# A change to a kernel

A Trainium2 kernel in raw Bass. Each change is traced through the code before it is run; then its result is given, and at the end why.

## The inputs

The reference program's inputs, by name, type and shape:

~~~text
x: float32 [625, 1024]
src: int32 [10625]
dst: int32 [10625]
edge_type_8: int32 [10625]
edge_weight: float32 [10625]
L0_gnn_W: float32 [1024, 1024]
L0_mix_Wq: float32 [1024, 1024]
L0_mix_Wk: float32 [1024, 1024]
L0_mix_Wv: float32 [1024, 1024]
L0_mix_proj: float32 [1024, 256]
L0_ffn_router_w: float32 [1024, 16]
L0_ffn_router_b: float32 [16]
L0_ffn_w_gate: float32 [16, 1024, 1408]
L0_ffn_w_up: float32 [16, 1024, 1408]
L0_ffn_w_down: float32 [16, 1408, 1024]
L0_ffn_sw_gate: float32 [1024, 1408]
L0_ffn_sw_up: float32 [1024, 1408]
L0_ffn_sw_down: float32 [1408, 1024]
L1_gnn_weight: float32 [8, 1024, 1024]
L1_gnn_root: float32 [1024, 1024]
L1_gnn_bias: float32 [1024]
L1_gnn_w_gate: float32 [2048, 1024]
L1_gnn_b_gate: float32 [1024]
L1_mix_Wqkv: float32 [1024, 3072]
L1_mix_bqkv: float32 [3072]
L1_mix_Wout: float32 [1024, 1024]
L1_mix_bout: float32 [1024]
L1_mix_omega: float32 [64, 256]
L1_ffn_w_router: float32 [1024, 8]
L1_ffn_w1: float32 [8, 1024, 64]
L1_ffn_w3: float32 [8, 1024, 64]
L1_ffn_w2: float32 [8, 64, 1024]
L1_ffn_ws1: float32 [1024, 64]
L1_ffn_ws3: float32 [1024, 64]
L1_ffn_ws2: float32 [64, 1024]
~~~

## The kernel

This version passes the check below. Parts that the changes do not touch are left out, as marked.

~~~python
import concourse.bass as bass
from concourse import mybir
ALU = mybir.AluOpType
ACT = mybir.ActivationFunctionType
F32 = mybir.dt.float32
F32R = mybir.dt.float32r
BF16 = mybir.dt.bfloat16
I32 = mybir.dt.int32
U32 = mybir.dt.uint32
U16 = mybir.dt.uint16
I16 = mybir.dt.int16
AX = mybir.AxisListType.X
N, D, T, TP = 625, 1024, 5, 125
# ... lines 14 to 22 left out
FB = F0 // 128
# ... lines 24 to 34 left out
    def up(self, *keys):
        self.n += self.step
        for k in keys:
            self.at[k] = self.n
        return self.sem, self.step
# ... lines 40 to 50 left out
    def wait_ge(self, sig, *key):
        v = sig.n if not key else sig.at.get(key[0], 0) if self.counting else sig.at[key[0]]
        if v > self.had.get(sig.name, 0):
            self.e.wait_ge(sig.sem, v)
            self.had[sig.name] = v
class Banks:
    def __init__(self, nc):
        self.ps = nc.alloc_psum_tensor("ps", [128, 8, 512], F32)
        self.emptied = [Sig(nc, f"bank{b}_emptied") for b in range(8)]
        self.begin()
    def begin(self):
        self.next, self.held, self.group, self.need, self.outs = 0, set(), {}, {}, {}
        self.last = [None] * 8
# ... lines 64 to 71 left out
    def take(self, key, n=1, wide=1):
# ... lines 73 to 83 left out
        self.need[key] = [[self.last[b + j] for j in range(wide) if self.last[b + j]] for b in got]
        for i, b in enumerate(got):
            for j in range(wide):
                self.last[b + j] = (self.emptied[b], ("all", key, i))
        self.group[key] = got
        return got
    def before(self, key, i=None):
        return self.need[key][i] if i is not None else [x for y in self.need[key] for x in y]
# ... lines 92 to 94 left out
    def done(self, key, i=0, tag=None):
        return self.emptied[self.group[key][i]], (key, i, tag)
# ... lines 97 to 110 left out
class Weights:
# ... lines 112 to 117 left out
        self.add(keys[0], src, n, region, with_it=keys[1:])
        self.add(keys[1], src, n, region, part=1)
# ... lines 120 to 135 left out
    def place(self, raws, rings):
        self.place_loads(raws[1], rings[1])
        for r in (0, 2, 3):
            mine = [c for c in self.all if c.region == r]
            was, held, slot, i = {}, {}, 0, 0
            for c in mine:
                if c.raw is None:
# ... lines 143 to 154 left out
    def due(self, key, done, ahead=None):
# ... lines 156 to 184 left out
def tt(e, out, x, y, op):
    return e.tensor_tensor(out, x, y, op)
def ts(e, out, x, s1, s2, op0, op1=None):
    return e.tensor_scalar(out, x, s1, s2, op0) if op1 is None else e.tensor_scalar(out, x, s1, s2, op0, op1)
def stt(e, out, x, s, y, op0, op1):
    return e.scalar_tensor_tensor(out=out, in0=x, scalar=s, in1=y, op0=op0, op1=op1)
# ... lines 191 to 196 left out
class Program:
    def __init__(self, nc, a, out):
# ... lines 199 to 208 left out
        self.ps = Banks(nc)
        self.sigs = {}
        self.units = []
        self.width = {f0: 3 if f0 + 3 == FB else 2 for f0 in range(0, FB - 1, 2)}
        for f0, n in self.width.items():
            for f in range(f0, f0 + n):
                self.units += [("gate", f0, f), ("up", f0, f)]
            self.units += [("down", f0, h) for h in range(2)]
# ... lines 217 to 221 left out
    def memory(self, nc):
# ... lines 223 to 320 left out
        pair("heT", R3 + 12544, FB * C0)
# ... lines 322 to 329 left out
        for i in range(7):
            at(f"yg{i}", R3 + i * 4096 if i < 6 else R1, 1024)
# ... lines 332 to 426 left out
        for n in ("vs", "sl", "pos", "wi", "sd", "sg_", "sdp"):
# ... lines 428 to 433 left out
    def s(self, name):
        if name not in self.sigs:
            self.sigs[name] = Sig(self.nc, name)
        return self.sigs[name]
    def landed(self, name):
        name = "landed_" + RAWS.get(name, name)
        if name not in self.sigs:
            self.sigs[name] = Sig(self.nc, name, 16)
        return self.sigs[name]
    def weights(self):
# ... lines 444 to 462 left out
        def unit(i, region):
            kind, f0, z = self.units[i]
# ... lines 465 to 468 left out
            else:
                for i in range(0, self.width[f0], 2):
                    n = min(2, self.width[f0] - i)
                    W.add(("swd", f0, z, i // 2), a["swd"][z][:, (f0 + i) * 512:(f0 + i + n) * 512], n * 512, region)
# ... lines 473 to 477 left out
        def downs(e):
            for i in range(FB // 2):
                W.add_two([("wd", e, 2 * i), ("wd", e, 2 * i + 1)], a["wd"][e, i], 1024, 1)
            W.add(("wd", e, FB - 1), a["wd_last"][e], 1024, 1)
# ... lines 482 to 530 left out
        for program in (self.tensor, self.scalar, self.vector, self.gpsimd, self.sync):
# ... lines 532 to 663 left out
    def a_high(self, q, key, ahead=None):
        for c in self.W.due(key, self.split, ahead):
            q.wait_ge(self.landed(c.raw), c.key)
            self.a_place(q, c)
            q.e.activation(c.hi, c.at, ACT.Copy).then_inc(*self.s("high").up(c.key))
# ... lines 669 to 721 left out
                c = slice(k * 128, (k + 1) * 128)
                ins = mm3(q.e, [outs[keys[1]][i]], (hi[:, c], lo[:, c]), [self.Tk(k)[i]], k == 0, k == KD - 1)
            if i:
                ins.then_inc(*self.s("product").up(keys[1]))
            else:
                for t in range(3, T):
                    self.t_turn_norm(q, L, t)
    def t_trn(self, q, key, name="T"):
        outs = self.t_pair(q, key)
        hi, lo = self.t_chunk(q, key)
        for k in range(KD):
            c = slice(k * 128, (k + 1) * 128)
            ins = mm3(q.e, outs, (hi[:, c], lo[:, c]), self.Tk(k, name), k == 0, k == KD - 1)
        ins.then_inc(*self.s("product").up(key))
    def t_by_block(self, q, name, h, nk, lhs, more=()):
        group = (name, *more, h)
        bs = self.ps.take(group, T)
        keys = [(name, *more, h, i) for i in range((nk + 1) // 2)]
        parts = [self.t_chunk(q, key) for key in keys]
        for t in range(T):
            for emptied in self.ps.before(group, t):
                q.wait_ge(*emptied)
            for k in range(nk):
                c = slice(k % 2 * 512, (k % 2 + 1) * 512)
                ins = mm3(q.e, [self.ps.one(bs[t], TP)], lhs(k, t), [tuple(z[:, c] for z in parts[k // 2])], k == 0, k == nk - 1)
            ins.then_inc(*self.s("product").up((*group, "t", t), *keys))
    def t_nat(self, q, name, h, nk, lhs, ready=None, more=(), slot=None, last=None):
        group = (name, *more, h)
        if slot:
            self.ps.held, self.ps.next = set(range(8)) - set(self.slot_banks), self.slot_banks[0]
        bs = self.ps.take(group, T)
        if slot is not None:
            self.ps.held, self.slot_banks = set(bs), bs
        for i in range((nk + 1) // 2):
            key = (name, *more, h, i)
            if last and i == 3:
                last()
            hi, lo = self.t_chunk(q, key)
            n = min(2, nk - 2 * i)
            steps = [(j, t) for j in range(n) for t in range(T)] if (nk < KD or i < 3) and not (name == "rel" and h == i == 0) else [(j, t) for t in range(T) for j in range(n)]
            for at, (j, t) in enumerate(steps):
                k = 2 * i + j
                if ready:
                    q.wait_ge(*ready(k, t))
                if k == 0:
                    for emptied in self.ps.before(group, t):
                        q.wait_ge(*emptied)
                c = slice(j * 512, (j + 1) * 512)
                ins = mm3(q.e, [self.ps.one(bs[t], TP)], lhs(k, t), [(hi[:, c], lo[:, c])], k == 0, k == nk - 1)
                if k == nk - 1:
                    ins.then_inc(*self.s("product").up((*group, "t", t), key))
                elif at == len(steps) - 1:
                    ins.then_inc(*self.s("product").up(key))
                if slot is not None:
                    self.t_sum(q, slot + 10 * i + at)
        self.ps.held = set()
    def v_add_x1(self, q, group, h, t):
        c = slice(t * D + h * 512, t * D + (h + 1) * 512)
        q.wait_ge(self.s("product"), (*group, "t", t))
        q.wait_ge(*self.xd)
# ... lines 782 to 794 stand in the diff
                self.v_stats(q, stats, t, h)
                self.v_aggregate(q, t)
                if t == 2:
                    self.v_variance(q, stats, 0, 3)
        self.xd = self.ps.done(group, T - 1)
    def v_stats(self, q, L, t, c):
        o = self.m["st"][0:TP, t * 12 + c * 6:t * 12 + c * 6 + 6]
        i = self.m["x"][0:TP, t * D + c * 512:t * D + (c + 1) * 512]
        q.e.bn_stats(o, i).then_inc(*self.s("stats").up((L, t, c)))
        self.stats_at = (L, t, c)
    def v_aggregate(self, q, t):
        q.wait_ge(self.s("stats"), self.stats_at)
        q.e.bn_aggr(self.m["mv"][0:TP, 2 * t:2 * t + 2], self.m["st"][0:TP, t * 12:(t + 1) * 12]).then_inc(*self.s("deviation").up())
    def t_features(self, q):
        self.t_count(q, "weighted", T, self.m["wssc"])
        self.ps.held = set(self.ps.take("Wk", 4))
        for o in range(KD):
            for t in {6: (0,), 7: (1,)}.get(o, ()):
                q.wait_ge(self.landed("cst_all"), 0)
                self.t_turn_norm(q, 0, t)
            self.t_feature(q, "Wk", o)
        for t in range(2, T):
            self.t_turn_norm(q, 0, t)
        self.ps.held = set()
    def t_feature(self, q, n, o):
        e, m, ps = q.e, self.m, self.ps
        bs = ps.group[n]
        if o == 0:
            for emptied in ps.before(n):
                q.wait_ge(*emptied)
            for i in range(2):
                q.wait_ge(*self.low(("proj", i)))
        hi, lo = self.t_chunk(q, (n, o))
        for k in range(KD):
            R = [(m["proj_h"][:, k * 256:(k + 1) * 256], m["proj_l"][:, k * 256:(k + 1) * 256])]
            c = slice(k * 128, (k + 1) * 128)
            ins = mm3(e, [ps.one(bs[o // 2], 128, (o % 2) * 256, 256)], (hi[:, c], lo[:, c]), R, k == 0, k == KD - 1)
        ins.then_inc(*self.s("product").up((n, o)))
    def t_count(self, q, name, nb, scan):
        e, m, ps = q.e, self.m, self.ps
        tot = scan[0:TP, EC - 1:nb * EC:EC]
        b, = ps.take(("counts", name), 1)
        for emptied in ps.before(("counts", name)):
            q.wait_ge(*emptied)
        q.wait_ge(self.s("sorted"), (name, "scan"))
        q.wait_ge(self.s("sorted"), "trib")
        mm(e, ps.one(b, TP, 0, nb), m["trib"][0:TP, 0:TP], tot, True, True)
        mm(e, ps.one(b, TP, 64, nb), m["oneb"][0:TP, 0:TP], tot, True, True).then_inc(*self.s("sort_sums").up(name))
    def a_keep(self, q, n, name, pieces=range(4)):
        for i in pieces:
            q.wait_ge(self.s("product"), (n, 2 * i + 1 if n == "Wk" else KD - 1))
            c = slice(i * 512, (i + 1) * 512)
            q.e.activation(self.m[name + "_h"][:, c], self.ps.one(self.ps.group[n][i]), ACT.Copy).then_inc(*self.ps.out(n, i, "high"))
    def v_keep(self, q, n, name, pieces=range(4)):
        for i in pieces:
            c = slice(i * 512, (i + 1) * 512)
            q.wait_ge(*self.ps.done(n, i, "high"))
            lo_of(q.e, self.m[name + "_l"][:, c], self.ps.one(self.ps.group[n][i]), self.m[name + "_h"][:, c]).then_inc(*self.ps.out(n, i, "low"))
    def a_features(self, q):
        q.wait_ge(self.s("row_of_zeros"), 0)
# ... lines 855 to 876 left out
    def v_features(self, q):
# ... lines 878 to 891 left out
        for j in range(2, T):
            q.wait_ge(S)
            stt(e, blk, srcf, float(TP * j), blk, ALU.is_ge, ALU.add).then_inc(*S.up("blk"))
        dat = m["dat"][0:TP, :].rearrange("p (c f) -> p c f", f=4)
        q.wait_ge(S)
        stt(e, dat[:, :, 0], blk, -float(TP), srcf, ALU.mult, ALU.add)
# ... lines 898 to 914 left out
        for t in range(T):
            q.wait_ge(self.landed(f"x{t}"), 0)
            for c in range(2):
                self.v_stats(q, 0, t, c)
# ... lines 919 to 921 left out
        self.xd = self.s("stats"), self.stats_at
# ... lines 923 to 934 left out
        e, m, ps, S = q.e, self.m, self.ps, self.s("sorted")
# ... lines 936 to 938 left out
        before, total = ps.one(b, TP, 0, nb), ps.one(b, TP, 64, nb)
# ... lines 940 to 966 left out
    def v_groups(self, q, end, at, off, unit, key):
# ... lines 968 to 972 left out
        for b in range(1, T - 1):
            q.wait_ge(S)
            stt(e, at, iota, end[:, b:b + 1], at, ALU.is_ge, ALU.add).then_inc(*S.up())
# ... lines 976 to 990 left out
    def v_index(self, q, pos, tmp, nch, idx, key):
# ... lines 992 to 998 left out
        stt(e, pos, tmp, -128.0, pos, ALU.mult, ALU.add).then_inc(*S.up())
        q.wait_ge(S)
        stt(e, pos, pos, float(nch), tmp, ALU.mult, ALU.add).then_inc(*S.up())
        q.wait_ge(S)
        e.tensor_copy(idx, pos).then_inc(*S.up(key))
    def v_sort(self, q, step):
# ... lines 1005 to 1007 left out
        if step == 0:
# ... lines 1009 to 1011 left out
            for j in range(2, T):
                q.wait_ge(S)
                stt(e, blk, dstf, float(TP * j), blk, ALU.is_ge, ALU.add).then_inc(*S.up())
# ... lines 1015 to 1017 left out
        if step == 2:
            stt(e, dat[:, :, 0], typf, float(N), srcf, ALU.mult, ALU.add).then_inc(*S.up())
            stt(e, dat[:, :, 1], blk, -float(TP), dstf, ALU.mult, ALU.add).then_inc(*S.up())
# ... lines 1021 to 1069 left out
        e, ps = q.e, self.ps
# ... lines 1071 to 1082 left out
    def a_norm(self, q, L, t):
# ... lines 1084 to 1086 left out
        q.e.activation(rows(self.m["nat_h"][0:TP, :], T)[:, t, :], self.layernorm_of(L)[0][t], ACT.Copy).then_inc(*self.s("norm_high").up((L, t)))
    def a_normalize(self, q, L, t):
        m = self.m
        q.wait_ge(self.s("deviation"), (L, "shift", 3 if L and t > 2 else 0))
        q.e.activation(self.layernorm_of(L)[0][t], rows(self.x, T)[:, t, :], ACT.Identity, bias=m["shift"][0:TP, t:t + 1],
                       scale=m["nrm"][0:TP, t:t + 1]).then_inc(*self.s("normalized").up((L, t)))
# ... lines 1093 to 1117 left out
    def a_turned_norm(self, q, L, t):
        ps = self.ps
# ... lines 1120 to 1122 left out
        for j in range(2):
            src = ps.one(ps.group["ln", L, t][j], 128, 0, 4 * TP).rearrange("p (k n) -> p k n", k=4)
            q.e.activation(Th[:, 4 * j:4 * j + 4, t * TP:(t + 1) * TP], src, ACT.Copy).then_inc(*ps.out(("ln", L, t), j, "high"))
# ... lines 1126 to 1129 left out
    def v_deviation(self, q, L, a, b):
        e, m = q.e, self.m
        S = self.s("deviation")
        r0, r1, r2, rs, shift = (m[n][0:TP, a:b] for n in ("r0", "r1", "r2", "nrm", "shift"))
        q.wait_ge(self.s("root"), (L, a))
        e.reciprocal(r2, r1).then_inc(*S.up())
        q.wait_ge(S)
        tt(e, r1, r2, r2, ALU.mult).then_inc(*S.up())
        q.wait_ge(S)
        tt(e, r1, r1, r0, ALU.mult).then_inc(*S.up())
        q.wait_ge(S)
        ts(e, r1, r1, -0.5, 1.5, ALU.mult, ALU.add).then_inc(*S.up())
        q.wait_ge(S)
        tt(e, rs, r2, r1, ALU.mult).then_inc(*S.up())
        q.wait_ge(S)
        stt(e, shift, m["mv"][0:TP, 2 * a:2 * b:2], -1.0, rs, ALU.mult, ALU.mult).then_inc(*S.up((L, "shift", a)))
# ... lines 1146 to 1161 left out
    def v_layernorm0(self, q):
        self.v_variance(q, 0, 0, T)
        self.v_deviation(q, 0, 0, T)
# ... lines 1165 to 1173 left out
    def v_layernorm(self, q, L):
# ... lines 1175 to 1178 left out
        self.v_deviation(q, L, 3, T)
# ... lines 1180 to 1192 left out
        m, ps = self.m, self.ps
# ... lines 1194 to 1204 left out
    def t_mix0(self, q):
        e, m, ps = q.e, self.m, self.ps
# ... lines 1207 to 1239 left out
        self.t_nat(q, "W0", 0, KD, self.Tt, last=lambda: self.t_count(q, "related", T, m["ssc"]))
# ... lines 1241 to 1264 left out
        m, ps = self.m, self.ps
# ... lines 1266 to 1284 left out
    def a_elu_high(self, q, piece):
        group, h, _, x0, x1, hi, _ = piece
        q.wait_ge(*self.ps.done(group, 0, h))
        q.e.activation(hi, x1, ACT.Copy).then_inc(*self.s("elu_high").up((*group, h)))
    def a_mix0(self, q):
        e, m, ps = q.e, self.m, self.ps
# ... lines 1291 to 1298 left out
        for k in range(KD):
            q.wait_ge(self.s("mix0_sums"), ("xk", k))
            e.activation(m["xk_h"][:, k * 256:(k + 1) * 256], ps.one(ps.group["xk", k][0], 128, 0, 256), ACT.Copy).then_inc(*ps.out(("xk", k), 0, "high"))
        for piece in pieces[T:]:
            self.a_elu(q, piece)
        for h in range(2):
            for i in range(4):
                self.a_high(q, ("W0", h, i))
            for t in range(T):
                q.wait_ge(self.s("product"), ("W0", h, "t", t))
                e.activation(self.spread(h, t)[0], ps.one(ps.group["W0", h][t], TP), ACT.Copy).then_inc(*ps.out(("W0", h), t, "high"))
        for k in range(KD):
            self.a_high(q, ("WvT", k))
        for i in range(4):
            q.wait_ge(self.s("product"), ("WvT", KD - 1))
            e.activation(m["kv0_h"][:, i * 512:(i + 1) * 512], ps.one(ps.group["kv"][i]), ACT.Copy).then_inc(*ps.out("kv", i, "high"))
# ... lines 1315 to 1338 left out
    def v_elu_sum(self, q, piece):
        e, ps = q.e, self.ps
# ... lines 1341 to 1343 left out
        stt(e, x1, src(), 0.0, x1, ALU.max, ALU.add).then_inc(*ps.out(group, 0, h))
# ... lines 1345 to 1348 left out
        e, m, ps = q.e, self.m, self.ps
# ... lines 1350 to 1396 left out
    def v_num(self, q, h, t):
# ... lines 1398 to 1401 left out
        stt(q.e, self.x[:, c], self.ps.one(self.ps.group[key][0], TP), self.m["nrm"][0:TP, t:t + 1], self.x[:, c], ALU.mult, ALU.add).then_inc(*self.ps.out(key))
        self.xd = self.ps.done(key)
    def t_adjacency(self, q):
        e, m, ps = q.e, self.m, self.ps
# ... lines 1406 to 1419 left out
    def a_adjacency(self, q):
        e, m, ps = q.e, self.m, self.ps
        for c in range(NW):
# ... lines 1423 to 1429 left out
            e.activation(lh, lc, ACT.Copy, scale=m["sw_h"][:, c:c + 1].bitcast(F32)).then_inc(*self.s("sources_weighted").up(("high", c)))
            e.activation(ll, lc, ACT.Copy, scale=m["sw_l"][:, c:c + 1].bitcast(F32)).then_inc(*self.s("sources_weighted").up(("low", c)))
# ... lines 1432 to 1439 left out
        e, m, ps, regs = q.e, self.m, self.ps, self.regs
# ... lines 1441 to 1470 left out
        e, m, ps = q.e, self.m, self.ps
# ... lines 1472 to 1484 left out
    def a_spread(self, q):
        e, m = q.e, self.m
        for t in range(T):
            q.wait_ge(*self.ps.done(("weight", NG - 1)))
            e.activation(self.by_targets("aw_h", t), self.by_targets("Aw", t), ACT.Copy).then_inc(*self.s("A_high").up(t))
        self.a_high(q, ("om", 0))
        self.a_high(q, ("rw", 0))
    def v_spread(self, q):
        e, m, ps = q.e, self.m, self.ps
# ... lines 1494 to 1499 left out
        for t in range(T):
# ... lines 1501 to 1506 left out
            for h in range(2):
                c = slice(t * D + h * 512, t * D + (h + 1) * 512)
                q.wait_ge(self.s("aggregated"), ("half", t, h))
                q.wait_ge(*self.xd)
                tt(e, self.x[:, c], ps.one(ps.group["agg", t][h], TP), self.x[:, c], ALU.add).then_inc(*ps.out(("agg", t), h))
                q.wait_ge(*ps.done(("agg", t), h))
                self.v_stats(q, 1, t, h)
            self.v_aggregate(q, t)
            if t == 2:
                self.v_variance(q, 1, 0, 3)
                self.v_deviation(q, 1, 0, 3)
        self.xd = ps.done(("agg", T - 1), 1)
    def t_route(self, q, R, step):
        e, m, ps = q.e, self.m, self.ps
# ... lines 1521 to 1538 left out
        if step == 5 and R == 0:
# ... lines 1540 to 1542 left out
            q.wait_ge(self.s("routed"), (0, "chosen"))
# ... lines 1544 to 1548 left out
        if step == 5 and R == 1:
# ... lines 1550 to 1552 left out
            q.wait_ge(self.s("routed"), (1, "cwa"))
# ... lines 1554 to 1557 left out
    def a_route(self, q, R, step):
# ... lines 1559 to 1561 left out
        if step == 2:
            ne = (16, 8)[R]
            q.wait_ge(self.s("routed"), (R, "shifted"))
            q.e.activation(m["pr"][0:TP, 0:T * ne], m["lg"][0:TP, 0:T * ne], ACT.Exp).then_inc(*self.s("exp_logits").up(R))
        if step == 5 and R == 1:
            for j, n in ((0, 4 * TP), (1, TP)):
# ... lines 1568 to 1570 left out
                q.e.activation(m["cwT_h"][:, c], self.ps.one(self.ps.group["cw"][j], 128, 0, n), ACT.Copy).then_inc(*self.ps.out("cw", j, "high"))
    def v_route(self, q, R, step):
        e, m, ps, S = q.e, self.m, self.ps, self.s("routed")
# ... lines 1574 to 1628 left out
    def v_chosen(self, q):
        e, m, S = q.e, self.m, self.s("routed")
        v8 = m["v8"][0:TP, :].rearrange("p (t e) -> p t e", t=T)
        v2 = m["vs"][0:TP, :].rearrange("p (t k) -> p t k", t=T)
# ... lines 1633 to 1641 left out
    def v_places(self, q, step):
        e, m, ps, S = q.e, self.m, self.ps, self.s("routed")
# ... lines 1644 to 1653 left out
        if step == 7:
# ... lines 1655 to 1657 left out
            stt(e, r3(sg), i8k, float(C0), r3(pf), ALU.mult, ALU.add)
# ... lines 1659 to 1670 left out
            q.wait_ge(S)
            stt(e, r3(sg), i8k, float(C0), r3(pf), ALU.mult, ALU.add).then_inc(*S.up())
            q.wait_ge(S)
            e.tensor_copy(m["sgi"][0:TP, :], sg).then_inc(*S.up("from"))
            tt(e, m["vs"][0:TP, :], m["vs"][0:TP, :], wi, ALU.mult).then_inc(*S.up("share"))
        for t in {8: (0, 1), 9: (2, 3), 10: (4,)}.get(step, ()):
            c = slice(t * D, (t + 1) * D)
            q.wait_ge(*self.xd)
            q.wait_ge(*self.normalized(1, t))
            tt(e, self.x[:, c], self.x[:, c], m["xn"][0:TP, c], ALU.add).then_inc(*self.s("x_plus_xn").up(t))
            self.xd = self.s("x_plus_xn"), t
    def hid_at(self, k, j, c=slice(0, NT)):
        return self.m[f"hid2_{j}"][:, c] if k == 2 else self.m[f"hid_{j}"][:, k * NT:(k + 1) * NT][:, c]
    def hid(self, f0):
        return lambda k, t: tuple(self.hid_at(k, j, slice(t * TP, (t + 1) * TP)) for j in "hl")
    def t_unit(self, q, i):
        kind, f0, z = self.units[i]
        if kind == "gate":
            self.t_trn(q, ("swg", z))
        elif kind == "up":
            self.t_trn(q, ("swu", z))
        else:
            if i == len(self.units) - 1:
                self.t_by_block(q, "swd", z, self.width[f0], self.hid(f0), (f0,))
            else:
                self.t_nat(q, "swd", z, self.width[f0], self.hid(f0), lambda k, t: (self.s("hid_low"), f0 + k), (f0,))
    def a_unit(self, q, i):
        e, m, ps = q.e, self.m, self.ps
        kind, f0, z = self.units[i]
        if kind == "gate":
            self.a_high(q, ("swg", z))
            q.wait_ge(self.s("product"), ("swg", z))
            if z:
                q.wait_ge(*ps.done(("swu", z - 1)))
            e.activation(two(m["sg"]), ps.two(ps.group["swg", z][0]), ACT.Silu).then_inc(*ps.out(("swg", z)))
        elif kind == "up":
            self.a_high(q, ("swu", z))
            q.wait_ge(*ps.done(("swu", z)))
            if f0:
                q.wait_ge(self.s("product"), ("swd", f0 - 2, 1, 0))
            e.activation(self.hid_at(z - f0, "h"), m["hf"], ACT.Copy).then_inc(*self.s("hid_high").up(z))
        else:
            for j in range((self.width[f0] + 1) // 2):
                self.a_high(q, ("swd", f0, z, j))
    def v_unit(self, q, i):
        e, m, ps = q.e, self.m, self.ps
        kind, f0, z = self.units[i]
        if kind == "gate":
            self.v_low(q, ("swg", z))
        elif kind == "up":
            self.v_low(q, ("swu", z))
            q.wait_ge(self.s("product"), ("swu", z))
            q.wait_ge(*ps.done(("swg", z)))
            if z:
                q.wait_ge(self.s("hid_high"), z - 1)
                q.wait_ge(self.s("hid_low"), z - 1)
            tt(e, two(m["hf"]), ps.two(ps.group["swu", z][0]), two(m["sg"]), ALU.mult).then_inc(*ps.out(("swu", z)))
            q.wait_ge(self.s("hid_high"), z)
            lo_of(e, self.hid_at(z - f0, "l"), m["hf"], self.hid_at(z - f0, "h")).then_inc(*self.s("hid_low").up(z))
        else:
# ... lines 1731 to 1741 stand in the diff
            if i:
                self.t_unit(q, i)
            if i < 5:
                self.t_route(q, 0, i + 1)
        for i in range(11, 15):
            if i == 14:
                self.t_enter(q, 0)
            self.t_unit(q, i)
        u = 15
        for x in range(E0):
            self.t_up(q, "wg", x)
            self.t_up(q, "wu", x)
            if x < E0 - 1:
                self.t_enter(q, x + 1)
            if x:
                self.t_down(q, x - 1)
            if x < E0 - 6 or x == E0 - 1:
                self.t_unit(q, u)
                u += 1
        self.t_down(q, E0 - 1)
        for i in range(u, len(self.units)):
            self.t_unit(q, i)
    def t_enter(self, q, x):
        ps, xin = self.ps, self.m["xin"]
        bs = ps.take(("enter", x), 2)
        for emptied in ps.before(("enter", x)):
            q.wait_ge(*emptied)
        q.wait_ge(self.landed("tokens"), x)
        for k in range(KD):
            ins = q.e.transpose(ps.one(bs[k // 4], 128, (k % 4) * C0, C0), xin[0:C0, k * 128:(k + 1) * 128], self.ident[0:C0, 0:C0])
        ins.then_inc(*self.s("turned_tokens").up(x))
    def t_up(self, q, n, x):
        ps = self.ps
        ps.held = set(ps.group["wg", x]) if n == "wu" else set()
        bs = ps.take((n, x), 3)
        ps.held = set()
        for emptied in ps.before((n, x)):
            q.wait_ge(*emptied)
        for j in range(2):
            q.wait_ge(*ps.done(("enter", x), j, "low"))
        for k in range(KD):
            if n == "wg" and x and k == 4:
                self.t_turn(q, x - 1)
            c = self.W.all[self.W.of[n, x, k]]
            L = tuple(self.m[f"xe{x % 2}_{j}"][:, k * C0:(k + 1) * C0] for j in "hl")
            outs = [ps.one(bs[i], C0, 0, b - a) for i, (a, b) in enumerate(UPS)]
            q.wait_ge(self.s("high"), c.key)
            mm_high(q.e, outs, L, [c.hi[:, a:b] for a, b in UPS], k == 0)
            q.wait_ge(*self.low(c.key))
            ins = mm_low(q.e, outs, L[0], [c.lo[:, a:b] for a, b in UPS], k == KD - 1)
            ins.then_inc(*self.s("product").up((n, x, k)))
    def t_turn(self, q, x):
        ps = self.ps
        bs = ps.take(("turn", x), 3)
        for emptied in ps.before(("turn", x)):
            q.wait_ge(*emptied)
        for i in range(3):
            q.wait_ge(*ps.done(("wu", x), i))
        for f in range(FB):
            ins = q.e.transpose(ps.one(bs[f // 4], 128, (f % 4) * C0, C0), self.m["eg"][0:C0, f * 128:(f + 1) * 128], self.ident[0:C0, 0:C0])
        ins.then_inc(*self.s("turned_hidden").up(x))
    def t_down(self, q, x):
        ps = self.ps
        ps.held = set(ps.group["wu", x + 1]) if x < E0 - 1 else set()
        bs = ps.take(("down", x), 2)
        ps.held = set()
        for emptied in ps.before(("down", x)):
            q.wait_ge(*emptied)
        for j in range(3):
            q.wait_ge(*ps.done(("turn", x), j, "low"))
        for f in range(FB):
            if x == E0 - 2 and f == 8:
                self.t_turn(q, E0 - 1)
            c = self.W.all[self.W.of["wd", x, f]]
            L = tuple(self.m["heT_" + j][:, f * C0:(f + 1) * C0] for j in "hl")
            outs = [ps.one(bs[i], C0) for i in range(2)]
            q.wait_ge(self.s("high"), c.key)
            mm_high(q.e, outs, L, [c.hi[:, i * 512:(i + 1) * 512] for i in range(2)], f == 0)
            q.wait_ge(*self.low(c.key))
            ins = mm_low(q.e, outs, L[0], [c.lo[:, i * 512:(i + 1) * 512] for i in range(2)], f == FB - 1)
            ins.then_inc(*self.s("product").up(("wd", x, f)))
    def a_experts(self, q):
        e, m, ps = q.e, self.m, self.ps
        self.a_route(q, 0, 0)
        for i in range(11):
            if i > 3:
                self.a_route(q, 0, i + 1)
            self.a_unit(q, i)
            if i < 4:
                self.a_route(q, 0, i + 1)
        self.a_high(q, ("swd", 2, 1, 0), 2)
        for i in range(11, 15):
            if i == 14:
                for j in range(2):
                    self.a_entered(q, 0, j)
            self.a_unit(q, i)
        u = 15
        for x in range(E0):
            for k in range(KD):
                self.a_high(q, ("wg", x, k))
                if x and k > 4:
                    self.a_turned(q, x - 1, k - 5)
            for i, (a, b) in enumerate(UPS):
                q.wait_ge(self.s("product"), ("wg", x, KD - 1))
                if x:
                    q.wait_ge(self.s("turned_hidden"), x - 1)
                e.activation(m["eg"][0:C0, a:b], ps.one(ps.group["wg", x][i], C0, 0, b - a), ACT.Silu).then_inc(*ps.out(("wg", x), i))
            for k in range(KD):
                self.a_high(q, ("wu", x, k))
            if x:
                for f in range(FB):
                    self.a_high(q, ("wd", x - 1, f))
                    if 3 <= f < 5 and x < E0 - 1:
                        self.a_entered(q, x + 1, f - 3)
                if x == E0 - 1:
                    for j in range(3):
                        self.a_turned(q, x, j)
                self.a_down(q, x - 1)
            else:
                for j in range(2):
                    self.a_entered(q, 1, j)
            if x < E0 - 6 or x == E0 - 1:
                self.a_unit(q, u)
                u += 1
        for f in range(FB):
            self.a_high(q, ("wd", E0 - 1, f))
# ... lines 1868 to 1873 stand in the diff
    def a_entered(self, q, x, j):
        hi, _, src = self.entered(x, j)
        q.wait_ge(self.s("turned_tokens"), x)
        if x > 1:
            q.wait_ge(self.s("product"), ("wu", x - 2, KD - 1))
        else:
            q.wait_ge(self.s("turned_logits"), 0)
        q.e.activation(hi, src, ACT.Copy).then_inc(*self.ps.out(("enter", x), j, "high"))
    def v_entered(self, q, x, j):
        hi, lo, src = self.entered(x, j)
        q.wait_ge(*self.ps.done(("enter", x), j, "high"))
        lo_of(q.e, lo, src, hi).then_inc(*self.ps.out(("enter", x), j, "low"))
    def turned(self, x, j):
        n = min(4, FB - 4 * j) * C0
        c = slice(4 * j * C0, 4 * j * C0 + n)
        return self.m["heT_h"][:, c], self.m["heT_l"][:, c], self.ps.one(self.ps.group["turn", x][j], 128, 0, n)
    def a_turned(self, q, x, j):
        hi, _, src = self.turned(x, j)
        q.wait_ge(self.s("turned_hidden"), x)
        if x:
            q.wait_ge(self.s("product"), ("wd", x - 1, FB - 1))
        q.e.activation(hi, src, ACT.Copy).then_inc(*self.ps.out(("turn", x), j, "high"))
    def v_turned(self, q, x, j):
        hi, lo, src = self.turned(x, j)
        q.wait_ge(*self.ps.done(("turn", x), j, "high"))
        lo_of(q.e, lo, src, hi).then_inc(*self.ps.out(("turn", x), j, "low"))
    def a_down(self, q, x):
        eo = self.m["eo"][0:C0, :]
        q.wait_ge(self.s("product"), ("wd", x, FB - 1))
        if x:
            q.wait_ge(self.landed("expert"), x - 1)
        for i in range(2):
            q.e.activation(eo[:, i * 512:(i + 1) * 512], self.ps.one(self.ps.group["down", x][i], C0), ACT.Copy).then_inc(*self.ps.out(("down", x), i))
        for i in range(2):
            q.wait_ge(*self.ps.done(("down", x), i))
        q.e.dma_start(self.eo[x * C0:(x + 1) * C0, :], eo).then_inc(*self.landed("expert").up(x))
    def v_experts(self, q):
        e, m, ps = q.e, self.m, self.ps
        self.v_route(q, 0, 0)
        for i in range(11):
            if i > 3:
                self.v_route(q, 0, i + 1)
            if i == 10:
                self.v_low(q, ("swd", 2, 0, 0))
                self.v_low(q, ("swd", 2, 1, 0), 2)
            self.v_unit(q, i)
            if i < 4:
                self.v_route(q, 0, i + 1)
        for i in range(11, 15):
            if i == 14:
                for j in range(2):
                    self.v_entered(q, 0, j)
            self.v_unit(q, i)
        u = 15
        for x in range(E0):
            for k in range(KD):
                self.v_low(q, ("wg", x, k))
                if x and k > 4:
                    self.v_turned(q, x - 1, k - 5)
            for k in range(KD):
                self.v_low(q, ("wu", x, k))
            if x:
                for f in range(FB):
# ... lines 1937 to 1944 left out
            else:
                for i in range(3):
                    self.v_product(q, 0, i)
                for j in range(2):
                    self.v_entered(q, 1, j)
            if x < E0 - 6 or x == E0 - 1:
                self.v_unit(q, u)
                u += 1
        for f in range(FB):
            self.v_low(q, ("wd", E0 - 1, f))
        end = len(self.units)
        for i in range(u, end - 2):
            self.v_unit(q, i)
            if i == end - 4:
                for t in range(2):
                    self.v_combine(q, t)
        self.v_low(q, ("swd", self.units[end - 2][1], 0, 0))
        self.v_combine(q, 2)
        self.v_low(q, ("swd", self.units[end - 2][1], 0, 1))
        for i in range(end - 2, end):
            self.v_unit(q, i)
    def v_product(self, q, x, i):
        m, ps = self.m, self.ps
        a, b = UPS[i]
        q.wait_ge(self.s("product"), ("wu", x, KD - 1))
        q.wait_ge(*ps.done(("wg", x), i))
        tt(q.e, m["eg"][0:C0, a:b], ps.one(ps.group["wu", x][i], C0, 0, b - a), m["eg"][0:C0, a:b], ALU.mult).then_inc(*ps.out(("wu", x), i))
    def v_combine(self, q, t):
        m = self.m
        c = slice(t * D, (t + 1) * D)
        for k in range(2):
            i = 2 * t + k
            q.wait_ge(self.landed(f"gathered{i % 7}"), i)
            q.wait_ge(self.s("routed"), "share")
            q.wait_ge(*self.xd)
            stt(q.e, self.x[:, c], m[f"yg{i % 7}"][0:TP, :], m["vs"][0:TP, i:i + 1], self.x[:, c], ALU.mult, ALU.add).then_inc(*self.s("combined").up(i))
            self.xd = self.s("combined"), i
    def p_experts(self, q):
        e, m = q.e, self.m
        q.wait_ge(self.s("routed"), "to")
        q.wait_ge(self.landed("no_tokens"), 0)
        for i in range(2 * T):
            q.wait_ge(*self.normalized(1, i // 2))
            to = bass.IndirectOffsetOnAxis(ap=m["sdi"][0:TP, i:i + 1].bitcast(U32), axis=0)
            e.indirect_dma_start(self.ei[:, :], to, m["xn"][0:TP, (i // 2) * D:(i // 2 + 1) * D], None).then_inc(*self.landed("placed").up(i))
        for x in range(E0):
            q.wait_ge(self.landed("placed"), 2 * T - 1)
            q.wait_ge(self.s("x_plus_xn"), T - 1)
            if x:
                q.wait_ge(self.s("turned_tokens"), x - 1)
            e.dma_start(m["xin"][0:C0, :], self.ei[x * C0:(x + 1) * C0, :]).then_inc(*self.landed("tokens").up(x))
            if x < 9:
                self.p_scatter(q, x)
        q.wait_ge(self.s("routed"), "from")
        q.wait_ge(self.s("product"), ("wd", E0 - 1, FB - 1))
        q.wait_ge(self.landed("expert"), E0 - 1)
        q.wait_ge(*self.ps.done(("wu", E0 - 1), 2))
        for i in range(2 * T):
            if i > 6:
# ... lines 2004 to 2024 stand in the diff
            for f, g in shares(TP):
                q.e.dma_start(self.d_xn[f:g, t * D:(t + 1) * D], self.m[f"lnx{t}"][f:g, :]).then_inc(*self.landed("kept_rows").up(t))
    def om(self, s, a, b):
        return tuple(self.m["om_" + j][:, s * 256 + a:s * 256 + b] for j in "hl")
    def blocks(self):
        keys = [(n, h, i) for n in ("root", "Wout") for h in range(2) for i in range(4)] + [("zgate", 0, 1, i) for i in range(4)]
        return [(b, key, 10 * b) for b, key in enumerate(keys)]
    def t_sum(self, q, slot):
        m, ps = self.m, self.ps
        if slot not in self.summed_at:
            return
        c = self.summed_at[slot]
        g, j = c // GC, c % GC
        key = ("sum", g)
        if j == 0:
            ps.next = self.sum_next
            ps.take(key, 2)
            self.sum_next = ps.next
        q.wait_ge(self.s("row_targets"), c)
        q.wait_ge(self.s("rows_low"), c)
        for h in range(2):
            if j == 0:
                for emptied in ps.before(key, h):
                    q.wait_ge(*emptied)
            for i, part in enumerate((m[f"gh{c % NH}"], m[f"gl{c % NR}"])):
                ins = mm(q.e, ps.one(ps.group[key][h], TP), m[f"gs{c % NS}"][:, 0:TP], part[:, h * 512:(h + 1) * 512],
                         j == 0 and i == 0, j == GC - 1 and i == 1)
            ins.then_inc(*self.s("summed").up((c, h)))
    def a_rows(self, q, c):
        m = self.m
        off, to = m[f"go{c % 2}"], m[f"gs{c % NS}"]
        if c >= NS:
            q.wait_ge(self.s("summed"), (c - NS, 1))
        else:
            q.wait_ge(self.s("feature_low"), ("q", 7, 1))
            if c:
                q.wait_ge(self.s("attended"), 7)
        q.e.activation(off, self.iota[:, 0:128], ACT.Abs, bias=m["gtl"][:, c:c + 1]).then_inc(*self.s("row_offsets").up(c))
        q.wait_ge(self.s("row_offsets"), c)
        q.wait_ge(self.s("row_weights"), 1)
        q.e.activation(to, off, ACT.Relu, bias=m["sd"][:, 0:1], scale=-1.0).then_inc(*self.s("row_targets").up(c))
        q.wait_ge(self.landed(f"rows{c % NR}"), c)
        if c < NH:
            q.wait_ge(self.s("attention_sums"), ("out", 7, 1))
        else:
            q.wait_ge(self.s("summed"), (c - NH, 1))
        q.e.activation(m[f"gh{c % NH}"], m[f"gr{c % NR}"], ACT.Copy, scale=m["gw"][:, c:c + 1]).then_inc(*self.s("rows_high").up(c))
    def v_rows(self, q, c):
        m = self.m
        q.wait_ge(self.s("rows_high"), c)
        stt(q.e, m[f"gl{c % NR}"], m[f"gr{c % NR}"], m["gw"][:, c:c + 1], m[f"gh{c % NH}"].bitcast(F32), ALU.mult, ALU.subtract).then_inc(*self.s("rows_low").up(c))
    def v_sum(self, q, g):
        m, ps = self.m, self.ps
        if g % 8 == 0:
            q.wait_ge(self.s("sorted"), "goff")
            q.e.reg_load(self.regs, m["goff"][0:1, g:g + 8])
        v = q.e.snap(self.regs[g % 8], min_val=0, max_val=(T - 1) * D)
        for h in range(2):
            u = m["ua"][0:TP, h * 512:(T - 1) * D + h * 512 + 512][:, bass.ds(v, 512)]
# ... lines 2084 to 2119 left out
        ps = self.ps
# ... lines 2121 to 2168 left out
        e, m, ps = q.e, self.m, self.ps
# ... lines 2170 to 2192 left out
        ps = self.ps
        self.slot_banks = [1, 2, 3, 4, 5]
        ps.held, ps.next = {0, 6, 7}, 1
        ps.take(("root", 0), T)
        ps.held, ps.next = set(self.slot_banks), 6
# ... lines 2198 to 2200 left out
        ps.next = 0
        self.t_turn_values(q, 7, 0)
        self.t_root(q, 0, (1,))
        ps.next = 0
        self.t_turn_values(q, 7, 1)
        ps.next = 6
        self.t_attend(q, 7, 0)
        self.t_root(q, 1, (0,))
        ps.next = 6
# ... lines 2210 to 2212 left out
        ps = self.ps
# ... lines 2214 to 2227 left out
        m, ps = self.m, self.ps
# ... lines 2229 to 2236 left out
        m, ps = self.m, self.ps
# ... lines 2238 to 2247 left out
        m, ps = self.m, self.ps
# ... lines 2249 to 2258 left out
        m, ps = self.m, self.ps
# ... lines 2260 to 2272 left out
        ps = self.ps
# ... lines 2274 to 2282 left out
        m, ps = self.m, self.ps
# ... lines 2284 to 2293 left out
        ps = self.ps
# ... lines 2295 to 2303 left out
        e, m, ps = q.e, self.m, self.ps
# ... lines 2305 to 2314 left out
        m, ps = self.m, self.ps
# ... lines 2316 to 2322 left out
        e, m, ps = q.e, self.m, self.ps
# ... lines 2324 to 2326 left out
        A, B = slice(0, 64), slice(64, 128)
# ... lines 2328 to 2341 left out
        e, m, ps = q.e, self.m, self.ps
# ... lines 2343 to 2354 left out
        e, m, ps = q.e, self.m, self.ps
# ... lines 2356 to 2399 left out
    def a_values(self, q, p):
# ... lines 2401 to 2406 left out
        q.e.activation(hi, src, ACT.Copy).then_inc(*self.s("values_high").up(p))
# ... lines 2408 to 2414 left out
    def a_part(self, q, k):
        q.wait_ge(self.s("attended"), k)
        q.wait_ge(self.s("attention_sums"), ("kv", 7, 1) if k in (0, 1, 4, 5) else ("out", 7, 1) if k in (2, 3) else ("out", 7, 0))
        q.e.activation(self.m[f"oh{k}"], self.m["oT"][:, k * NT:(k + 1) * NT], ACT.Copy).then_inc(*self.s("out_high").up(k))
# ... lines 2419 to 2421 left out
    def a_kvf(self, q, p, s):
# ... lines 2423 to 2425 left out
        q.e.activation(self.m[f"kvf{s}"], self.ps.one(self.ps.group["kv", p, s][0], 128, 0, 256), ACT.Copy).then_inc(*self.ps.out(("kv", p, s)))
    def a_kw(self, q, p, s):
# ... lines 2428 to 2430 left out
        q.e.activation(self.m[f"kw{s}_h"], self.ps.one(self.ps.group["kw", p, s][0], 128, 0, 256), ACT.Copy).then_inc(*self.ps.out(("kw", p, s), 0, "high"))
# ... lines 2432 to 2434 left out
    def a_out(self, q, p, s):
        num = (slice(0, 64), slice(64, 128))[s]
        q.wait_ge(self.s("attention_sums"), ("out", p, s))
        q.e.activation(two(self.m["oT"][num, p * NT:(p + 1) * NT]), self.ps.two(self.ps.group["out", p, s][0], num), ACT.Copy).then_inc(*self.ps.out(("out", p, s), 0, "num"))
# ... lines 2439 to 2446 left out
        m, ps = self.m, self.ps
# ... lines 2448 to 2455 left out
        e, m, ps = q.e, self.m, self.ps
# ... lines 2457 to 2511 left out
        self.ps.next = 6
# ... lines 2513 to 2532 left out
    def t_blocks(self, q, r):
        ps = self.ps
# ... lines 2535 to 2537 left out
        for s, (n, j) in enumerate(STEPS):
# ... lines 2539 to 2550 left out
            for x, k in steps:
# ... lines 2552 to 2560 left out
                last = (x, k) == steps[-1]
                if j == 1 and k == 1:
                    ins.then_inc(*self.s("product").up(("block", r, s, x), *([("block", r, s)] if last else [])))
                elif last:
                    ins.then_inc(*self.s("product").up(("block", r, s)))
    def t_counts(self, q):
        m, ps = self.m, self.ps
# ... lines 2568 to 2597 left out
    def a_mixed(self, q, n):
        q.wait_ge(self.s("mixed"), n)
        q.e.activation(self.m[f"s{n}_h"], self.m[f"s{n}"], ACT.Copy).then_inc(*self.s("high").up(("mixed", n)))
# ... lines 2601 to 2605 left out
    def a_block_high(self, q, r, s):
# ... lines 2607 to 2617 left out
        q.e.activation(hi, src, ACT.Copy).then_inc(*self.s("high").up(("block", r, s)))
# ... lines 2619 to 2642 left out
    def a_leave(self, q, h, t):
        q.wait_ge(self.s("product"), ("rel", 0, h, "t", t))
        q.e.activation(self.y_at(h, t), self.ps.one(self.ps.group["rel", 0, h][t], TP), ACT.Copy).then_inc(*self.ps.out(("rel", 0, h), t))
    def a_block_leaves(self, q, r, s):
        ps = self.ps
# ... lines 2648 to 2652 left out
        for x, (h, t) in enumerate(places):
# ... lines 2654 to 2656 left out
            q.e.activation(self.y_at(h, t), ps.one(ps.group[g, r][i], TP), ACT.Copy).then_inc(*ps.out((g, r), i, tag))
    def v_block_leaves(self, q, r, s):
        ps = self.ps
# ... lines 2660 to 2756 left out
        ps = self.ps
# ... lines 2758 to 2760 left out
    def v_counts(self, q, t):
        e, m, ps = q.e, self.m, self.ps
# ... lines 2763 to 2768 left out
        stt(e, by(ct), m["gblk"][0:TP, :].unsqueeze(2).to_broadcast([TP, NG, GC * 8]), float(t), by(cs), ALU.is_equal, ALU.mult).then_inc(*S.up())
# ... lines 2770 to 2826 left out
    def a_window(self, q):
        ahead = 2
        for b, key, slot in self.blocks():
            for i in range(10):
# ... lines 2831 to 2836 left out
                if c is not None and c + ahead < NW:
# ... lines 2838 to 2841 left out
    def v_window(self, q):
        ps = self.ps
        ahead = 2
        self.ud = self.landed("bias_of_u"), 0
        for b, key, slot in self.blocks():
            for i in range(10):
# ... lines 2848 to 2853 left out
                if c is not None and c % GC == GC - 1:
                    self.v_sum(q, c // GC)
                if c is not None and c + ahead < NW:
# ... lines 2857 to 2859 left out
                if b in (11, 15) and i % 2:
                    q.wait_ge(self.s("x_with"), "bout")
                    self.v_add_x1(q, ("Wout", (b - 11) // 4), (b - 11) // 4, i // 2)
# ... lines 2863 to 2865 left out
            if b == 15:
                self.xd = ps.done(("Wout", 1), T - 1)
# ... lines 2868 to 2873 left out
    def t_gate(self, q):
        ps = self.ps
        for h in range(2):
# ... lines 2877 to 2881 left out
            for part in (1, 0):
                for i in range(4):
# ... lines 2884 to 2889 left out
                    first, last = part == 1 and i == 0, part == 0 and i == 3
                    for at, (j, t) in enumerate([(j, t) for j in range(2) for t in range(T)] if not last else [(j, t) for t in range(T) for j in range(2)]):
# ... lines 2892 to 2899 left out
                        ins = mm3(q.e, [ps.one(bs[t], TP)], self.Tt(k, t, "T" if part else "uT"), [(hi[:, c], lo[:, c])], first and j == 0, last and j == 1)
                        if last and j == 1:
                            ins.then_inc(*self.s("product").up((*group, "t", t), key))
                        elif not last and at == 2 * T - 1:
# ... lines 2904 to 2919 left out
        ps = self.ps
# ... lines 2921 to 2935 left out
    def a_turned_u(self, q, t):
# ... lines 2937 to 2939 left out
        for j in range(2):
            hi, _, src = self.turned_u(t, j)
            q.e.activation(hi, src, ACT.Copy).then_inc(*self.ps.out(("turned_u", t), j, "high"))
        q.e.activation(u, u, ACT.Tanh).then_inc(*self.s("tanh").up(t))
    def v_turned_u(self, q, t):
        e, m, ps = q.e, self.m, self.ps
# ... lines 2946 to 2965 left out
    def v_gate(self, q):
        e, m, ps = q.e, self.m, self.ps
        for h in range(2):
# ... lines 2969 to 2973 left out
            for t in range(T):
# ... lines 2975 to 2982 left out
                if h and t == 3:
                    self.v_deviation(q, 3, 0, 3)
# ... lines 2985 to 2987 left out
                self.v_stats(q, 3, t, h)
# ... lines 2989 to 2992 left out
        self.xd = self.s("gated"), (1, T - 1)
# ... lines 2994 to 3037 left out
    def a_ffn(self, q):
        e, m, ps = q.e, self.m, self.ps
        self.a_route(q, 1, 0)
        for j in range(NF1):
# ... lines 3042 to 3059 left out
            for i in self.weighed(j):
                q.wait_ge(*ps.done(("cwj", i)))
                p = slice(0, 128) if i < NF1 - 1 else slice(64, 128)
                e.activation(m["gT_h"][p, i * NT:(i + 1) * NT], m[f"ga{i % 3}"][p], ACT.Copy).then_inc(*self.s("weighed_high").up(i))
# ... lines 3064 to 3066 left out
    def v_ffn(self, q):
        e, m, ps = q.e, self.m, self.ps
# ... lines 3069 to 3102 left out
        for h in range(2):
            for i in range(3):
                self.v_low(q, ("w2", h, i))
            self.v_add_x(q, ("w2", h), h)
    def v_weighted(self, q):
        e, m, S = q.e, self.m, self.s("routed")
# ... lines 3109 to 3117 left out
        stt(e, cwa[:, :, 0:8], pr, 2.0 / 3.0, o1, ALU.mult, ALU.mult).then_inc(*S.up((1, "cwa")))
def _arrays(i):
# ... lines 3120 to 3158 left out
    r = {
# ... lines 3160 to 3164 left out
        "swd": by_half(f["L0_ffn_sw_down"]), "wg": by_two(f["L0_ffn_w_gate"]), "wu": by_two(f["L0_ffn_w_up"]),
# ... lines 3166 to 3188 left out
~~~

## The check

Each version is built for the chip and then run in the instruction-level simulator with its race detector on. The run must end, and the outputs must be finite and agree with the reference within bounds. A version can fail by a data race, a semaphore race, a deadlock, NaN or inf, wrong values, a read of memory that it has not written, or a refusal by the build. The simulator fills memory that was never written with NaN and refuses most reads of bytes that still belong to an earlier tile. The race detector takes semaphore waits and drains, with what follows from them, as order. Queue order serves between TensorE's matmuls and transposes, except in the row-tile case below; on another engine it does not order a compute instruction's write after an earlier compute instruction's read, whatever the distance. It also counts as data races, when nothing orders them, two engines on one PSUM bank and 32-partition quadrant, reads included; two matmuls from different row tiles of one tiling mode into one bank and quadrant; and two Pool instructions in which different Q7 cores both read or both write the same 16 partitions, the cores being counted from each operand's start partition. A wait on an engine's compute instruction covers its earlier compute instructions. Most reads of SBUF or PSUM bytes last written under another tensor's name are refused, padding included.

## Change 1, to the kernel above

~~~diff
--- before.py
+++ after.py
@@ -782,13 +782,11 @@
         tt(q.e, self.x[:, c], self.ps.one(self.ps.group[group][t], TP), self.x[:, c], ALU.add).then_inc(*self.ps.out(group, t))
     def v_add_x(self, q, group, h, stats=None):
         for t in range(T):
-            if stats == 2 and t == 3:
-                self.v_deviation(q, stats, 0, 3)
             if stats == 2 and t > 2:
-                q.wait_ge(self.s("combined_by_gpsimd"), 2 * t + 1)
+                q.wait_ge(*self.xd)
                 self.v_stats(q, stats, t, 0)
             self.v_add_x1(q, group, h, t)
-            if stats is not None and stats != 2 and t == 3:
+            if stats is not None and t == 3:
                 self.v_deviation(q, stats, 0, 3)
             if stats is not None:
                 q.wait_ge(*self.ps.done(group, t))
@@ -1731,11 +1729,17 @@
             for j in range((self.width[f0] + 1) // 2):
                 self.v_low(q, ("swd", f0, z, j))
             last = self.width[f0] == 3
-            if last and z:
-                q.wait_ge(*self.xd)
-                for t in range(3):
-                    self.v_stats(q, 2, t, 0)
-            self.v_add_x(q, ("swd", f0, z), z, 2 if last and z else None)
+            if last and not z:
+                for t in range(T):
+                    if t > 2:
+                        q.wait_ge(self.s("combined_by_gpsimd"), 2 * t + 1)
+                    self.v_add_x1(q, ("swd", f0, z), z, t)
+                    if t < 3:
+                        q.wait_ge(*self.ps.done(("swd", f0, z), t))
+                        self.v_stats(q, 2, t, 0)
+                self.xd = self.ps.done(("swd", f0, z), T - 1)
+                return
+            self.v_add_x(q, ("swd", f0, z), z, 2 if last else None)
     def t_experts(self, q):
         self.t_first(q, 1, [("rw", 0), ("swg", 0)])
         for i in range(11):
@@ -1868,6 +1872,11 @@
         self.a_down(q, E0 - 1)
         for i in range(u, len(self.units)):
             self.a_unit(q, i)
+        q.wait_ge(self.s("routed"), "share")
+        for i in range(6, 2 * T):
+            y = m[f"yg{i % 7}"][0:TP, :]
+            q.wait_ge(self.landed(f"gathered{i % 7}"), i)
+            e.activation(y, y, ACT.Copy, scale=m["vs"][0:TP, i:i + 1]).then_inc(*self.s("gathered_weighted").up(i))
     def entered(self, x, j):
         c = slice(j * 4 * C0, (j + 1) * 4 * C0)
         return self.m[f"xe{x % 2}_h"][:, c], self.m[f"xe{x % 2}_l"][:, c], self.ps.one(self.ps.group["enter", x][j], 128, 0, 4 * C0)
@@ -2004,21 +2013,13 @@
                 q.wait_ge(self.s("combined"), i - 7)
             of = bass.IndirectOffsetOnAxis(ap=m["sgi"][0:TP, i:i + 1].bitcast(U32), axis=0)
             e.indirect_dma_start(m[f"yg{i % 7}"][0:TP, :], None, self.eo[:, :], of).then_inc(*self.landed(f"gathered{i % 7}").up(i))
-        for t in range(3, T):
-            self.p_combine(q, t)
-    def p_combine(self, q, t):
-        m = self.m
-        x = self.x[:, t * D:(t + 1) * D]
-        q.wait_ge(*self.ps.done(("swd", FB - 3, 0), t))
-        for i in (2 * t, 2 * t + 1):
-            y = m[f"yg{i % 7}"][0:TP, :]
-            q.wait_ge(self.landed(f"gathered{i % 7}"), i)
-            q.wait_ge(self.s("routed"), "share")
-            q.e.tensor_scalar(y, y, m["vs"][0:TP, i:i + 1], None, ALU.mult).then_inc(*self.s("gathered_weighted").up(i))
+        q.wait_ge(*self.ps.done(("swd", FB - 5, 1), T - 1))
+        for i in range(6, 2 * T):
+            x = self.x[:, i // 2 * D:(i // 2 + 1) * D]
             q.wait_ge(self.s("gathered_weighted"), i)
             if i % 2:
                 q.wait_ge(self.s("combined_by_gpsimd"), i - 1)
-            q.e.tensor_tensor(x, x, y, ALU.add).then_inc(*self.s("combined_by_gpsimd").up(i))
+            tt(e, x, x, m[f"yg{i % 7}"][0:TP, :], ALU.add).then_inc(*self.s("combined_by_gpsimd").up(i))
     def p_keep(self, q):
         for t in range(T):
             q.wait_ge(*self.normalized(2, t))
~~~

### Trace

1. The hunks in order.
- `v_add_x`: `v_deviation(q, 2, 0, 3)` moves behind `v_add_x1` of t=3. The wait before the half-0 stats of t=3,4 becomes `self.xd`. It touches x, st, mv, r0, r1, r2, nrm and shift.
- `v_unit`: the last z=0 down unit gets its own loop with `combined_by_gpsimd` waits, adds, stats for t<3, a new `self.xd` and a return. The z=1 unit loses its early stats.
- `a_experts`: four in-place ACT scalings of yg6, yg0, yg1, yg2 (i=6..9) by vs, each incrementing `gathered_weighted`.
- `p_experts`: `p_combine` goes. One wait on `("swd", FB - 5, 1)` is followed by four Pool adds into x rows 3 and 4.

2. Unit names. `self.width` gives 3 only where `f0 + 3 == FB`, so the last group is f0 = FB-3 and the one before is FB-5. `t_turn` fills three banks with `f // 4`, and the f0 grid needs FB odd, so FB is 9 or 11. With 11, the groups are 0,2,4,6,8 and there are 4*6+8 = 32 units. Unit 30 is ("down",8,0) and unit 31 is ("down",8,1). The new Pool wait names ("swd",6,1), t=4. That group was taken by `t_nat`, and its `ps.out` comes from `v_add_x1` on Vector, so the key exists.

3. Does Pool touch x rows 3,4 while Vector still does? Before the wait key, Vector finished all adds of groups 0..6. After it, units 24..29 are gates and ups, writing hf and hid. `v_combine` runs only with t = 0,1,2. The next Vector access to row 3 is `v_add_x1` at unit 30, t=3, behind `q.wait_ge(self.s("combined_by_gpsimd"), 7)`; row 4 is behind key 9. The earlier stats reads, `x_plus_xn` adds and "agg" adds are older Vector work, which a wait on the later Vector instruction covers. Layer norm reads by ACT were waited for by Vector through `normalized(1, t)`. Both halves of the row are protected, because the unit 31 adds follow the same waits on Vector.

4. Pool loop by hand. i=6: x row 3, yg6, waits weighted 6, no prior add. i=7: row 3, yg0, waits weighted 7 and combined 6. i=8: row 4, yg1, waits weighted 8; the row is disjoint from row 3. i=9: row 4, yg2, waits weighted 9 and combined 8. Every operand starts at partition 0, so each Q7 core keeps its own 16 partitions. The read-after-write pairs are waited for, and neither operand is in PSUM.

5. ACT scaling by hand. i=6 waits `landed("gathered6")` key 6. i=7 waits gathered0 key 7, the second DMA on that signal. Gather 7 was issued after `combined` 0, so Vector's read of yg0 precedes the overwrite, and the landing precedes ACT. Slots 1 and 2 go the same way with combined 1 and 2. vs is behind `routed` "share", waited for once before the loop. Input and output are one identical slice in a single instruction. Copy with a [P,1] scale pointer is a form ACTIVATE takes per the Trainium skill's ScalarE page, and both operands lie in SBUF. The value is y*vs, as before.

6. Is there a wait cycle now? Vector at unit 30, t=3 waits on Pool, Pool on ACT, and ACT first finishes `a_unit` for unit 31, that is `a_high` of ("swd",8,1,0) and ("swd",8,1,1). ACT also needs gathers 6..9, and the last three need combined 0..2. Those come from `v_combine(0)` and `v_combine(1)` after unit end-4 = 28, before unit 30, so that arm closes.

7. The other arm is `a_high` of the last chunks. It waits on `landed(c.raw)` and on whatever `a_place` waits for. Lows of ("swd",8,0,*) are issued before `v_unit(30)`'s add, and PE can finish unit 30 without any unit 30 add: its `before` entries name earlier groups, which ACT and Vector have emptied by then. So a high slot freed by any product up to unit 30 arrives. The danger is a raw slot for ("swd",8,1,1) that frees only at the low of ("swd",8,1,0), if Vector does that only in unit 31, or a default `ahead` that reaches later chunks. The deciding lines of `due`, `a_place` and the ring placement are left out. Two adjacent chunks sharing one raw buffer would defeat the streaming seen elsewhere, but nothing printed excludes it.

8. PE side of unit 31. `t_by_block` takes five banks; with rotation over eight, from b+5, it needs two banks of unit 30 again, t=0 and t=1. Those adds need no Pool result. Even if the choice included t=3 or 4, PE would only be delayed: ACT's explicit keys do not name unit 31's product.

9. Stats order. Unit 30 for t=0..2: add, `q.wait_ge(*self.ps.done(("swd", f0, z), t))`, then stats (2,t,0). Row halves are 512 wide; unit 31 writes half 1 only, so the half-0 stats remain current. For t=3,4, unit 31 runs stats (2,t,0) after `q.wait_ge(*self.xd)`. Before t=3, `self.xd` is still done of ("swd",8,0), t=4, because `v_add_x` reassigns it only after its loop. That covers both half-0 adds and follows combined 9.

10. Aggregation. `v_stats` sets `stats_at`; before `v_aggregate(q, 3)` it is (2,3,1), later on Vector than (2,3,0), so the wait covers both. For t=0 the latest is (2,0,1), later than (2,0,0). st's previous reader is the layer 1 `bn_aggr`, which increments `deviation`; `v_deviation(q, 1, 3, T)` waited on later counts of that signal, so the overwrite is ordered.

11. Moving `v_deviation(q, 2, 0, 3)`. `v_variance(q, 2, 0, 3)` still runs at t==2. Deviation then waits for the root from ACT, which comes after the scalings, and these need no result of unit 31. Deviation uses columns 0:3 and precedes any variance of 3:T. For other `stats` values the condition accepts what it accepted.

12. Removed waits. `p_combine` waited for unit 30's add; the order is now reversed by the keys 7 and 9, so each pair is still ordered. Later reuse of yg or vs is stronger if it follows Vector: Vector has seen combined 9, which follows weighted 9. Any reuse elsewhere sits in left-out lines, yet `combined_by_gpsimd` 9 remains the last key and still implies that ACT's and Pool's yg reads ended. A Vector row 3 or 4 add reads finite data, and only the order of additions changes, a rounding matter.

13. Weighing. No race, uninitialised read or illegal operand was found. The riskiest new access is Pool's early add into x rows 3,4, closed by `q.wait_ge(self.s("combined_by_gpsimd"), 2 * t + 1)` on one side and the ("swd", FB - 5, 1) wait on the other. The remaining risk is a hang through ACT's last `a_high` calls and the unseen raw ring. The forecast is a pass, with deadlock as the leading alternative.

Verdict before the run: it passes the check (chance of passing: 73 in 100).

### Result

The version passed the check. It also gave the right result on a Trainium2 chip.

## Why change 1 passed

A near version was refused by the build:

~~~text
ValueError: I-25281: Engine Pool is invalid for TensorScalarPtr instruction. Must be DVE. A scalar_tensor_tensor runs only on the Vector engine (DVE), and the compiler refuses the program. Use nc.vector.scalar_tensor_tensor
  line 539, in emit: block.gpsimd(self.gpsimd)
  line 597, in gpsimd: self.p_experts(q)
  line 2018, in p_experts: stt(e, x, m[f"yg{i % 7}"][0:TP, :], m["vs"][0:TP, i:i + 1], x, ALU.mult, ALU.add).then_inc(*self.s("combined_by_gpsimd").up(i))
  line 190, in stt: return e.scalar_tensor_tensor(out=out, in0=x, scalar=s, in1=y, op0=op0, op1=op1)
~~~

From that version to this one:

~~~diff
--- before.py
+++ after.py
@@ -1873,4 +1873,9 @@
         for i in range(u, len(self.units)):
             self.a_unit(q, i)
+        q.wait_ge(self.s("routed"), "share")
+        for i in range(6, 2 * T):
+            y = m[f"yg{i % 7}"][0:TP, :]
+            q.wait_ge(self.landed(f"gathered{i % 7}"), i)
+            e.activation(y, y, ACT.Copy, scale=m["vs"][0:TP, i:i + 1]).then_inc(*self.s("gathered_weighted").up(i))
     def entered(self, x, j):
         c = slice(j * 4 * C0, (j + 1) * 4 * C0)
@@ -2010,11 +2015,10 @@
             e.indirect_dma_start(m[f"yg{i % 7}"][0:TP, :], None, self.eo[:, :], of).then_inc(*self.landed(f"gathered{i % 7}").up(i))
         q.wait_ge(*self.ps.done(("swd", FB - 5, 1), T - 1))
-        q.wait_ge(self.s("routed"), "share")
         for i in range(6, 2 * T):
             x = self.x[:, i // 2 * D:(i // 2 + 1) * D]
-            q.wait_ge(self.landed(f"gathered{i % 7}"), i)
+            q.wait_ge(self.s("gathered_weighted"), i)
             if i % 2:
                 q.wait_ge(self.s("combined_by_gpsimd"), i - 1)
-            stt(e, x, m[f"yg{i % 7}"][0:TP, :], m["vs"][0:TP, i:i + 1], x, ALU.mult, ALU.add).then_inc(*self.s("combined_by_gpsimd").up(i))
+            tt(e, x, x, m[f"yg{i % 7}"][0:TP, :], ALU.add).then_inc(*self.s("combined_by_gpsimd").up(i))
     def p_keep(self, q):
         for t in range(T):
~~~

The refused near version and the passing version differ only in how the gathered rows are weighted. The near version did it on Pool with `stt(e, x, m[f"yg{i % 7}"][0:TP, :], m["vs"][0:TP, i:i + 1], x, ALU.mult, ALU.add)`. The message states the rule: a `scalar_tensor_tensor` runs only on the Vector engine, and the build refuses it on Pool.

The passing version splits the work. ACT scales in place with `e.activation(y, y, ACT.Copy, scale=m["vs"][0:TP, i:i + 1])`; the ScalarE page allows a [P,1] scale. Pool then runs only `tt(e, x, x, m[f"yg{i % 7}"][0:TP, :], ALU.add)`, a `tensor_tensor` on SBUF.

The split needs a hand-over, and `q.wait_ge(self.s("gathered_weighted"), i)` gives it; ACT waits for the landing and for "share" first. On x rows 3 and 4, the wait on `("swd", FB - 5, 1)` puts Vector's earlier adds before Pool, and `q.wait_ge(self.s("combined_by_gpsimd"), 2 * t + 1)` puts Pool before Vector's last adds.

The near run shows only the refusal. Races without those waits are not run.

The trace in hindsight. The forecast was right. Steps 4 and 5 decided it. Step 4 takes Pool's `tt` through i = 6 to 9 with its waits, and step 5 checks that ACT may take a [P,1] scale. Neither asked whether Pool may run each instruction form, which is where the near version fell.

Step 2 left FB as 9 or 11; its count for 11, 4*6+8 = 32 units, holds. Step 7 rested on left-out lines (`due`, `a_place`, ring placement), and step 8 assumed the rotation in `take`. The pass settles the hang doubt of step 7 for this build and run: the run ended in the simulator, and the chip gave the right result.

To carry over. When arithmetic moves to Pool, check the instruction form against the engine: the fused `scalar_tensor_tensor` is refused there, while `tensor_tensor` on SBUF operands was accepted. When a step is split between two engines, check the wait that hands over the bytes rewritten in place.
